# A change to a kernel

A Trainium2 kernel in Tile for eight cores. Each change is traced through the code before it is run; then its result is given, and at the end why.

## The inputs

From the reference program:

~~~python
kernel_name = 'mk_hybrid_d1_jaxref_r8_ef69be'
~~~

The reference program's inputs, by name, type and shape, before any split over the cores:

~~~text
L0_attn_a_hidden_states: bfloat16 [2, 1024, 256]
L0_attn_a_Wq: bfloat16 [256, 256]
L0_attn_a_bq: bfloat16 [256]
L0_attn_a_Wk: bfloat16 [256, 256]
L0_attn_a_bk: bfloat16 [256]
L0_attn_a_Wv: bfloat16 [256, 256]
L0_attn_a_bv: bfloat16 [256]
L0_attn_a_Wo: bfloat16 [256, 256]
L0_attn_a_bo: bfloat16 [256]
L0_attn_b_wq: bfloat16 [256, 256]
L0_attn_b_wk: bfloat16 [256, 64]
L0_attn_b_wv: bfloat16 [256, 64]
L0_attn_b_wo: bfloat16 [256, 256]
L0_ffn_w_gate: bfloat16 [256, 1024]
L0_ffn_w_up: bfloat16 [256, 1024]
L0_ffn_w_down: bfloat16 [1024, 256]
~~~

## The kernel

This version passes the check below.

~~~python
from contextlib import ExitStack, nullcontext
import ml_dtypes
import numpy as np
from concourse import bass, mybir
from concourse.libnrt import (
    PhysicalAddress,
    get_dma_mask_from_physical,
    logical_to_physical_core_id,
)
F32 = mybir.dt.float32
BF16 = mybir.dt.bfloat16
F16 = mybir.dt.float16
I32 = mybir.dt.int32
AF = mybir.ActivationFunctionType
OP = mybir.AluOpType
ENG = mybir.EngineType
P = 128
D = 256
H = 32
HD = 8
EPS = 1e-5
SCALE = 1.0 / float(np.sqrt(8.0))
GROUPS = [list(range(8))]
KVW = 208
def input_shard_spec():
    return {}
def _peer(arm, rank):
    base = arm.logical - arm.logical % 8
    me = int(arm) % 128
    ph = logical_to_physical_core_id(base + rank, arm.node_id_4, trn_type="TRN2") % 128
    return PhysicalAddress.from_phys(ph), get_dma_mask_from_physical(me, ph)
def _split_engines(masks):
    n = 16 // len(masks)
    taken, out = 0, []
    for m in masks:
        free = [e for e in range(16) if (m & ~taken) >> e & 1][:n]
        assert len(free) == n
        s = sum(1 << e for e in free)
        taken |= s
        out.append(s)
    return out, n
def kernel(tc, ins, outs):
    nc = tc.nc
    V, A, G, T, S = nc.vector, nc.scalar, nc.gpsimd, nc.tensor, nc.sync
    x_in = ins["L0_attn_a_hidden_states"]
    out = outs[0]
    bf = ml_dtypes.bfloat16
    j = np.arange(P)[:, None]
    i = np.arange(P)[None, :]
    eye = np.eye(P, dtype=np.float32)
    negd0 = np.where(j < i, -1e10, 0.0).astype(np.float32)
    keep0 = (j >= i).astype(np.float32)
    keep1 = (j < i).astype(np.float32)
    c_tab = nc.inline_tensor(np.concatenate([eye, negd0, keep0, keep1], axis=1).astype(bf), name="ctab")
    c_eyeh = nc.inline_tensor(eye.astype(np.float16), name="eyeh")
    keepw = np.stack([keep1 if (k % 4) > 0 else np.ones_like(keep1) for k in range(8)]).astype(bf)
    c_keepw = nc.inline_tensor(keepw, name="keepw")
    blk = (np.arange(P)[:, None] // HD == np.arange(16)[None, :]).astype(bf)
    c_blk = nc.inline_tensor(blk, name="blk")
    winm = np.zeros((P, 15, P), np.float32)
    winm[:, 7, :] = np.where(i < j, -1e10, 0.0)
    winm[:, 6, :] = np.where(i >= j, -1e10, 0.0)
    c_win = nc.inline_tensor(winm.reshape(P, 15 * P).astype(bf), name="winm")
    jrow = np.tile(np.repeat(3 - np.arange(4), 64), 2).reshape(1, 512)
    c_j = nc.inline_tensor(np.ascontiguousarray(np.broadcast_to(jrow, (P, 512)).astype(np.int32)), name="jtab")
    with ExitStack() as es:
        cp = es.enter_context(tc.sbuf_pool(name="const", bufs=1))
        wp = es.enter_context(tc.sbuf_pool(name="work", bufs=2))
        pp = es.enter_context(tc.sbuf_pool(name="probs", bufs=4))
        ps_s = es.enter_context(tc.psum_pool(name="ps_s", bufs=2))
        ps_m = es.enter_context(tc.psum_pool(name="ps_m", bufs=2))
        ps_pv = es.enter_context(tc.psum_pool(name="ps_pv", bufs=2))
        pid = S.partition_id()
        xt = cp.tile([P, 8, D], BF16, name="xt")
        xrows = x_in[:, :, :].flatten().rearrange("(r f) -> r f", f=D)
        batch_row = (pid // 4) * 1024
        def load_x(s):
            base = ((pid + s) % 4) * 256 + batch_row
            S.dma_start(
                out=xt[:, 2 * s : 2 * s + 2, :],
                in_=xrows[bass.ds(base, 256), :].rearrange("(t p) f -> p t f", p=P),
            )
        def load_w(eng, name, cols):
            t = cp.tile([P, 2, cols], BF16, name="w_" + name)
            eng.dma_start(out=t[:], in_=ins[name].rearrange("(k p) c -> p k c", p=P))
            return t
        def load_col(eng, name):
            t = cp.tile([P, 2], BF16, name="c_" + name)
            with nc.allow_non_contiguous_dma(reason="bias columns"):
                eng.dma_start(out=t[:], in_=ins[name].rearrange("(k p) -> p k", p=P))
            return t
        def load_row(eng, name):
            t = cp.tile([P, D], BF16, name="r_" + name)
            eng.dma_start(out=t[:], in_=ins[name][:].partition_broadcast(P))
            return t
        blkm = cp.tile([P, 16], BF16, name="blkm")
        A.dma_start(out=blkm[:], in_=c_blk[:, :])
        wq = load_w(A, "L0_attn_a_Wq", D)
        own = ((pid) % 4) * 256 + batch_row
        for t in range(2):
            S.dma_start(out=xt[:, t, :], in_=xrows[bass.ds(own + t * P, P), :])
        identh_t = cp.tile([P, P], F16, name="identh")
        S.dma_start(out=identh_t[:], in_=c_eyeh[:, :])
        identh = identh_t[:]
        wk = load_w(S, "L0_attn_a_Wk", D)
        bqc = load_col(S, "L0_attn_a_bq")
        bkc = load_col(S, "L0_attn_a_bk")
        wv = load_w(S, "L0_attn_a_Wv", D)
        bvb = load_row(S, "L0_attn_a_bv")
        load_x(1)
        load_x(2)
        load_x(3)
        xh = cp.tile([64, 4, D], BF16, name="xh")
        S.dma_start(out=xh[:], in_=xrows[bass.ds(pid * 256, 256), :].rearrange("(a p) f -> p a f", p=64))
        bob = load_row(S, "L0_attn_a_bo")
        wg = load_w(S, "L0_ffn_w_gate", 1024)
        wu = load_w(S, "L0_ffn_w_up", 1024)
        wd = cp.tile([P, 2, 4, D], BF16, name="wd")
        S.dma_start(out=wd[:], in_=ins["L0_ffn_w_down"].rearrange("(g p j) c -> p g j c", g=2, p=P))
        jt = cp.tile([P, 512], I32, name="jt")
        S.dma_start(out=jt[:], in_=c_j[:, :])
        wqb0 = load_w(S, "L0_attn_b_wq", D)
        wkb0 = load_w(S, "L0_attn_b_wk", 64)
        wvb = load_w(S, "L0_attn_b_wv", 64)
        ct = cp.tile([P, 4, P], BF16, name="ct")
        S.dma_start(out=ct[:], in_=c_tab[:, :].rearrange("p (a f) -> p a f", a=4))
        ident, nd0, kp0, kp1 = (ct[:, a, :] for a in range(4))
        kpw_t = cp.tile([P, P], BF16, name="kpw_t")
        S.dma_start(out=kpw_t[:], in_=c_keepw[bass.ds(pid, 1), :, :].rearrange("o p f -> (o p) f"))
        woh = cp.tile([P, 2, D], BF16, name="woh")
        wobh = cp.tile([P, 2, D], BF16, name="wobh")
        woa_v = ins["L0_attn_a_Wo"].rearrange("(k i d) n -> i k d n", i=2, d=8)
        wob_v = ins["L0_attn_b_wo"].rearrange("(v c i d) n -> c i v d n", v=8, c=2, i=2)
        for i2 in range(2):
            for c2 in range(2):
                S.dma_start(out=woh[c2 * 64 : c2 * 64 + 64, i2, :], in_=woa_v[i2, c2 * 8 : c2 * 8 + 8])
                S.dma_start(out=wobh[c2 * 64 : c2 * 64 + 64, i2, :], in_=wob_v[c2, i2])
        wz = cp.tile([P, 512], BF16, name="wz")
        V.memset(wz[:], 0.0)
        mhalf = cp.tile([P, 1], F32, name="mhalf")
        G.memset(mhalf[:], -0.5)
        epst = cp.tile([P, 1], F32, name="epst")
        V.memset(epst[:], EPS)
        warm = cp.tile([P, 1], F32, name="warm")
        A.activation(warm[:], epst[:], AF.Sqrt)
        msk = cp.tile([P, 16, 64], BF16, name="msk")
        V.tensor_copy(msk[:], blkm[:].unsqueeze(2).to_broadcast([P, 16, 64]))
        def evac_T(src, n=P, dst=None, tag="xnT"):
            pst = ps_m.tile([P, 2, P], F16, name="ps_t", tag="m")
            for c in range(2):
                newest_T[0] = T.transpose(pst[:, c, :], src[:, c * P : (c + 1) * P], identh)
            if dst is None:
                dst = wp.tile([P, 2, n], F16, name="xT", tag=tag + str(n))[:]
            newest_xT[0] = V.tensor_copy(dst, pst[:, :, 0:n])
            return dst
        xn_pad = [cp.tile([P, D], F16, name="xn_pad%d" % k) for k in range(3)]
        cT_pad = [cp.tile([P, 192], BF16, name="cT_pad%d" % k) for k in range(2)]
        hb_pad = [cp.tile([P, 9 * 64], BF16, name="hb_pad%d" % k) for k in range(2)]
        turn = {"xn": 0, "cT": 0, "hb": 0}
        def padded(kind, tiles):
            turn[kind] += 1
            return tiles[turn[kind] % len(tiles)]
        newest_xn = [None]
        newest_xT = [None]
        newest_aggr = [None]
        newest_T = [None]
        newest_sqrt = [None]
        newest_pow = [None]
        def stats(xa, n):
            st = wp.tile([n, 6], F32, name="st", tag="st")
            V.bn_stats(st[:], xa)
            mv = wp.tile([n, 2], F32, name="mv", tag="mv")
            newest_aggr[0] = V.bn_aggr(mv[:], st[:])
            return mv
        def rstd_pool(mv, n):
            ve = wp.tile([n, 1], F32, name="ve", tag="ve")
            V.tensor_scalar(ve[:], mv[:, 1:2], EPS, None, OP.add)
            r = wp.tile([n, 1], F32, name="r", tag="r")
            newest_pow[0] = G.tensor_tensor(r[:], ve[:], mhalf[0:n, :], OP.pow)
            return r
        def rstd_act(mv, n):
            sd = wp.tile([n, 1], F32, name="sd", tag="sd")
            newest_sqrt[0] = A.activation(sd[:], mv[:, 1:2], AF.Sqrt, bias=epst[0:n])
            r = wp.tile([n, 1], F32, name="ra", tag="ra")
            V.reciprocal(r[:], sd[:])
            return r
        def normed(xa, mv, r, n):
            xn = wp.tile([P, D], F16, name="xn", tag="xn") if n == P else padded("xn", xn_pad)
            newest_xn[0] = V.tensor_scalar(xn[0:n], xa, mv[:, 0:1], r[:], OP.subtract, OP.mult)
            return xn[:]
        KT = [cp.tile([P, 8, P], BF16, name="KT%d" % c) for c in range(2)]
        VA = cp.tile([P, 8, H, 9], BF16, name="VA")
        QB = [[cp.tile([P, 16, P], BF16, name="QB%d%d" % (h, c)) for c in range(2)] for h in range(2)]
        xbo = cp.tile([64, 4, D], F32, name="xbo")
        def expand_q(dst, q, tok, n=16):
            for a in range(0, 16, n):
                ins_ = V.tensor_tensor(dst[:, a : a + n, tok], q[:, tok].unsqueeze(1).to_broadcast([P, n, 64]),
                                       msk[:, a : a + n], OP.mult)
            return ins_
        HALF = (slice(0, 64), slice(64, P))
        def proj_q(t, xnT, c, eng, ps=None):
            psq = (ps or ps_m).tile([P, P], F32, name="psq", tag="s" if ps else "m")
            for kt in range(2):
                T.matmul(psq[:], wq[:, kt, c * P : (c + 1) * P], xnT[:, kt, :], start=kt == 0, stop=kt == 1)
            qs = wp.tile([P, P], BF16, name="qs", tag="qs")
            if eng is A:
                A.activation(qs[:], psq[:], AF.Identity, bias=bqf[:, c : c + 1])
            else:
                V.tensor_scalar(qs[:], psq[:], bqf[:, c : c + 1], None, OP.add)
            return qs
        def proj_k(t, xnT, cs):
            psk = ps_m.tile([P, 2, P], F32, name="psk", tag="m")
            for c in cs:
                for kt in range(2):
                    newest_proj[0] = T.matmul(psk[:, c, :], wk[:, kt, c * P : (c + 1) * P], xnT[:, kt, :],
                             start=kt == 0, stop=kt == 1)
            for c in cs:
                V.tensor_scalar(KT[c][:, t, :], psk[:, c, :], bkf[:, c : c + 1], None, OP.add)
        def proj_v(t, xnT):
            psv = ps_m.tile([P, D], F32, name="psv", tag="m")
            for kt in range(2):
                newest_proj[0] = T.matmul(psv[:], xnT[:, kt, :], wv[:, kt, :], start=kt == 0, stop=kt == 1)
            newest_v[0] = V.tensor_tensor(VA[:, t, :, 0:8], psv[:].rearrange("p (h d) -> p h d", d=8),
                            bvb[:].rearrange("p (h d) -> p h d", d=8), OP.add)
        newest_proj = [None]
        newest_v = [None]
        bqf = cp.tile([P, 2], F32, name="bqf")
        bkf = cp.tile([P, 2], F32, name="bkf")
        newest = [None]
        newest_cT = [None]
        newest_c = [None]
        newest_pv = [None]
        late = [None]
        def scores(u):
            sp = ps_s.tile([P, 1024], F32, name="sp", tag="s")
            neg = u["neg"]
            for b in range(2):
                q = u["q"](b)
                dst = sp[:, b * 512 : b * 512 + 512]
                if len(q.shape) == 3:
                    qdst = dst.rearrange("p (h t) -> p h t", h=q.shape[1])
                else:
                    qdst = dst.rearrange("p (v h t) -> p v h t", v=q.shape[1], h=q.shape[2])
                newest[0] = T.matmul(qdst, u["kt"], q, start=True, stop=neg is None)
                if neg is not None:
                    T.matmul(dst.rearrange("p (h t) -> p h t", t=64), ident,
                             neg.unsqueeze(1).to_broadcast([P, 8, 64]), start=False, stop=True)
            u["pr"] = pp.tile([P, 1024], BF16, name="pr", tag="p")
            A.activation(u["pr"][:], sp[:], AF.Exp, scale=SCALE)
            if u["keep"] is not None:
                pr3 = u["pr"][:].rearrange("p (h t) -> p h t", t=64)
                V.tensor_tensor(pr3, pr3, u["keep"].unsqueeze(1).to_broadcast([P, 16, 64]), OP.mult)
        def weigh(u):
            for k in range(8):
                newest_pv[0] = T.matmul(u["out"](k), u["pr"][:, k * P : (k + 1) * P], u["v"](k),
                         start=u["first"] and k == 0, stop=u["last"], skip_group_check=True)
        def keep_warm(n):
            wps = ps_pv.tile([P, 512], F32, name="warm_ps", tag="pv")
            with tc.issue_after(newest[0].ins):
                for _ in range(n):
                    newest[0] = T.matmul(wps[:], ident, QB[0][0][:, 0:4, :].rearrange("p h t -> p (h t)"),
                                         start=True, stop=True)
        pending = []
        chains = []
        near_end = [False]
        def advance():
            room = 420
            for ch in list(chains):
                if ch not in chains or (near_end[0] and ch["urgent"] != "late"):
                    continue
                ch["wait"] -= 1
                if ch["wait"] <= 0 and (ch["cost"] <= room or ch["urgent"]):
                    room -= ch["cost"]
                    with tc.issue_after(newest[0].ins):
                        step = next(ch["gen"], None)
                    if step is None:
                        chains.remove(ch)
                    else:
                        ch["wait"], ch["cost"] = step
        def finish(*names):
            while any(not names or ch["name"] in names for ch in chains):
                for ch in chains[::-1]:
                    if ch in chains and next(ch["gen"], None) is None:
                        chains.remove(ch)
        lock = [None]
        def hold(me):
            while lock[0] is not None and lock[0] is not me:
                yield 1, 0
            lock[0] = me
        def push(u, lag=2):
            if u is not None:
                scores(u)
                pending.append(u)
            while len(pending) > (lag if u is not None else 0):
                w = pending.pop(0)
                weigh(w)
                if w["after"] is not None:
                    name, gen, urgent = w["after"]()
                    chains.append(dict(name=name, gen=gen(urgent), urgent=urgent, cost=0, wait=0))
            if u is not None:
                advance()
            else:
                last = chains.pop()["gen"]
                ch = chains.pop()
                while ch["wait"] < 50:
                    ch["wait"], ch["cost"] = next(ch["gen"])
                late[0] = ch["gen"]
                with tc.high_priority():
                    newest[0] = newest_pv[0]
                    keep_warm(3)
                    next(last)
                    next(last)
                    newest[0] = newest_c[0]
                    keep_warm(2)
                    with tc.issue_after(newest_cT[0].ins):
                        next(late[0])
                    next(last)
                    with tc.issue_after(newest_xn[0].ins), tc.issue_after(newest[0].ins):
                        finish()
                    keep_warm(5)
                    for _ in last:
                        pass
        rl_all = cp.tile([P, 8, 16], F32, name="rl_all")
        def attn_out(n, parts, w, xres):
            rl = rl_all[:, n, :]
            cx = wp.tile([P, 16, 8], BF16, name="cxh", tag="cxh")
            for sl, pv in parts:
                V.reciprocal(rl[sl, :], pv[:, :, 8])
            for sl, pv in parts:
                V.tensor_tensor(cx[sl], pv[:, :, 0:8], rl[sl, :].unsqueeze(2).to_broadcast([pv.shape[0], 16, 8]), OP.mult)
            yield 2, 70
            pst = ps_m.tile([P, P], BF16, name="ps_c", tag="m")
            newest_c[0] = T.transpose(pst[:], cx[:].rearrange("p h d -> p (h d)"), ident)
            cT = padded("cT", cT_pad)
            newest_cT[0] = V.tensor_copy(cT[:, 0:P], pst[:])
            yield 1, 260
            pso = ps_m.tile([P, D], F32, name="pso", tag="m")
            for i2 in range(2):
                newest[0] = T.matmul(pso[:], cT[:, i2 * 64 : i2 * 64 + P], w[:, i2, :], start=i2 == 0, stop=i2 == 1)
            x1 = wp.tile([64, D], F32, name="x1", tag="x1", bufs=4)
            V.tensor_tensor(x1[:], pso[0:64], xres, OP.add)
            return x1
        def ln_T(x1, dst=None, final=False):
            mv = stats(x1, 64)
            r = rstd_act(mv, 64) if final else rstd_pool(mv, 64)
            if not final:
                yield 1, 0
            xn = normed(x1, mv, r, 64)
            yield 4 if final else 3, 130
            return evac_T(xn, 64, dst)
        def send_flag(after):
            flat = rl_all[:].rearrange("p a b -> p (a b)")
            cl = cp.tile([P, P], F32, name="flag_cl")
            G.tensor_scalar(cl[:], flat, 1e-30, 1e25, OP.max, OP.min)
            eq = cp.tile([P, P], BF16, name="flag_eq")
            V.tensor_tensor(eq[:], cl[:], flat, OP.is_equal)
            cnt = ps_pv.tile([P, P], F32, name="flag_cnt", tag="pv")
            T.matmul(cnt[:], ones[:], eq[:], start=True, stop=True)
            junk = cp.tile([1, P], F32, name="flag_junk")
            sm = cp.tile([1, 1], F32, name="flag_sum")
            with tc.issue_after(after.ins):
                A.activation(junk[:], cnt[0:1, :], AF.Identity, accum_out=sm[:])
            A.activation(flag[:], sm[:].to_broadcast([1, 32]), AF.Copy, scale=-1.0, bias=float(P * P))
            to_rank0(flag[:], flags[:])
        bad = cp.tile([1, 1], I32, name="bad")
        def count_flags():
            tot = cp.tile([1, 4], F32, name="tot")
            G.tensor_tensor(tot[:], flags[:, 0:4, 0], flags[:, 4:8, 0], OP.add)
            G.tensor_tensor(tot[:, 0:2], tot[:, 0:2], tot[:, 2:4], OP.add)
            G.tensor_tensor(tot[:, 0:1], tot[:, 0:1], tot[:, 1:2], OP.add)
            G.tensor_copy(bad[:], tot[:, 0:1])
        wg4 = wg[:].rearrange("p k (g q j) -> p k g j q", g=2, j=4)
        wu4 = wu[:].rearrange("p k (g q j) -> p k g j q", g=2, j=4)
        def final_ffn(x1, hT, dst):
            with tc.issue_after(newest_xT[0].ins):
                next(late[0])
            gu = [[ps_m.tile([P, 4, 64], F32, name=n, tag="m")[:] for n in ("pg", "pu")]]
            gu.append([ps_s.tile([P, 4, 64], F32, name=n, tag="s")[:] for n in ("pg", "pu")])
            shape = dict(ga=4, hh=4, ke=4, mx=2, mn=2, lo=3)
            tiles = {n: wp.tile([P, 2, w, 64], I32 if n == "ke" else F32, name=n, tag=n) for n, w in shape.items()}
            both = wp.tile([P, 2, 2, 4, 64], BF16, name="th", tag="th")
            sets = []
            for g in range(2):
                for dst_ps, w4 in zip(gu[g], (wg4, wu4)):
                    for jj in range(4):
                        for kt in range(2):
                            newest[0] = T.matmul(dst_ps[:, jj, :], w4[:, kt, g, jj, :], hT[:, kt, :],
                                                 start=kt == 0, stop=kt == 1)
                sets.append({n: t[:, g] for n, t in tiles.items()})
                sets[g].update(hb=both[:, 0, g], mk=both[:, 1, g], kf=tiles["ke"][:, g].bitcast(F32))
            hb = padded("hb", hb_pad)
            steps = (
                lambda g, s: A.activation(s["ga"], gu[g][0], AF.Silu),
                lambda g, s: V.tensor_tensor(s["hh"], s["ga"], gu[g][1], OP.mult),
                lambda g, s: V.scalar_tensor_tensor(s["ke"], s["hh"].bitcast(I32), 0x7FFFFFFC,
                                                    jt[:, 0:256].rearrange("p (j q) -> p j q", j=4),
                                                    OP.bitwise_and, OP.bitwise_or),
                lambda g, s: A.activation(s["hb"], s["hh"], AF.Copy),
                lambda g, s: V.tensor_tensor(s["mx"], s["kf"][:, 0:2], s["kf"][:, 2:4], OP.max),
                lambda g, s: V.tensor_tensor(s["mn"], s["kf"][:, 0:2], s["kf"][:, 2:4], OP.min),
                lambda g, s: V.tensor_tensor(s["lo"][:, 0], s["mx"][:, 0], s["mx"][:, 1], OP.min),
                lambda g, s: V.tensor_tensor(s["lo"][:, 1], s["mn"][:, 0], s["mn"][:, 1], OP.max),
                lambda g, s: V.tensor_tensor(s["lo"][:, 2], s["lo"][:, 0], s["lo"][:, 1], OP.max),
                lambda g, s: V.tensor_tensor(s["mk"], s["kf"], s["lo"][:, 2].unsqueeze(1).to_broadcast([P, 4, 64]),
                                             OP.is_ge),
                lambda g, s: V.tensor_tensor(hb[:, (1 - g) * 256 : (2 - g) * 256].rearrange("p (j q) -> p j q", j=4),
                                             s["hb"], s["mk"], OP.mult),
            )
            order = ((0, 0), (0, 1), (1, 0), (2, 0), (3, 0), (1, 1), (4, 0), (5, 0), (2, 1), (3, 1), (6, 0), (7, 0),
                     (4, 1), (5, 1), (8, 0), (6, 1), (9, 0), (7, 1), (10, 0), (8, 1), (9, 1), (10, 1))
            prev = None
            for n, g in order:
                if n == 0:
                    silu = steps[n](g, sets[g])
                elif n == 3:
                    steps[n](g, sets[g])
                else:
                    with tc.issue_after(prev.ins) if prev is not None else nullcontext():
                        prev = steps[n](g, sets[g])
                if (n, g) == (1, 0):
                    send_flag(silu)
                    with tc.issue_after(newest[0].ins):
                        for _ in late[0]:
                            pass
                if (n, g) == (3, 1):
                    count_flags()
                    keep_warm(6)
            pd = ps_m.tile([P, D], F32, name="pd", tag="m")
            for g in range(2):
                for jj in range(4):
                    m = g * 4 + jj
                    o = (1 - g) * 256 + jj * 64
                    T.matmul(pd[:], hb[:, o : o + P], wd[:, g, jj, :], start=m == 0, stop=m == 7)
            lock[0] = None
            V.tensor_tensor(dst, pd[0:64], x1, OP.add)
        def ffn(x1, dst, final=False, urgent=False):
            hT = yield from ln_T(x1, final=final)
            yield from hold(hT)
            if final:
                final_ffn(x1, hT, dst)
                return
            pg = ps_m.tile([P, 2, 4, 64], F32, name="pg", tag="m")
            pu = ps_m.tile([P, 2, 4, 64], F32, name="pu", tag="m")
            fl = lambda t: t[:].rearrange("p g j q -> p (g j q)")
            new = lambda name, dt=F32: wp.tile([P, 2, 4, 64], dt, name=name, tag=name)
            ga = new("ga")
            for dst_ps, w4 in ((pg, wg4), (pu, wu4)):
                for g in range(2):
                    if not urgent or (dst_ps is pg and g == 0):
                        yield 1, 260
                    for jj in range(4):
                        for kt in range(2):
                            T.matmul(dst_ps[:, g, jj, :], w4[:, kt, g, jj, :], hT[:, kt, :],
                                          start=kt == 0, stop=kt == 1)
                if dst_ps is pg:
                    th = new("th")
                    A.activation(fl(th), fl(pg), AF.Tanh, scale=0.5)
                    V.scalar_tensor_tensor(fl(ga), fl(th), 1.0, fl(pg), OP.add, OP.mult)
            lock[0] = None
            hh = new("hh")
            V.tensor_tensor(fl(hh), fl(ga), fl(pu), OP.mult)
            ke = new("ke", I32)
            V.scalar_tensor_tensor(fl(ke), fl(hh).bitcast(I32), 0x7FFFFFFC, jt[:], OP.bitwise_and, OP.bitwise_or)
            kf = ke[:].bitcast(F32)
            mx = wp.tile([P, 2, 2, 64], F32, name="mx", tag="mx")
            V.tensor_tensor(mx[:], kf[:, :, 0:2, :], kf[:, :, 2:4, :], OP.max)
            mn = wp.tile([P, 2, 2, 64], F32, name="mn", tag="mn")
            V.tensor_tensor(mn[:], kf[:, :, 0:2, :], kf[:, :, 2:4, :], OP.min)
            lo = wp.tile([P, 3, 2, 64], F32, name="lo", tag="lo")
            V.tensor_tensor(lo[:, 0], mx[:, :, 0, :], mx[:, :, 1, :], OP.min)
            V.tensor_tensor(lo[:, 1], mn[:, :, 0, :], mn[:, :, 1, :], OP.max)
            V.tensor_tensor(lo[:, 2], lo[:, 0], lo[:, 1], OP.max)
            if urgent == "late":
                yield 99, 0
            mk = new("mk")
            V.tensor_tensor(mk[:], kf, lo[:, 2].unsqueeze(2).to_broadcast([P, 2, 4, 64]), OP.is_ge)
            if urgent == "late":
                yield 99, 0
            hb = padded("hb", hb_pad)
            V.tensor_tensor(hb[:, 0:512], fl(hh), fl(mk), OP.mult)
            if urgent == "late":
                yield 99, 0
                pd = ps_pv.tile([P, D], F32, name="pd", tag="pv")
                for m in range(8):
                    newest[0] = T.matmul(pd[:], hb[:, m * 64 : m * 64 + P], wd[:, m // 4, m % 4, :],
                                         start=m == 0, stop=m == 7)
                y = wp.tile([64, D], F32, name="x1", tag="x1", bufs=4)
                A.activation(y[:], pd[0:64], AF.Copy, scale=0.5)
                G.tensor_tensor(dst, y[:], x1, OP.add)
                return
            yield 6, 0
            yield from hold(hT)
            pd = ps_m.tile([P, D], F32, name="pd", tag="m")
            for m in range(8):
                if m % 2 == 0 and m > 0 and not urgent:
                    yield 1, 260
                mm = T.matmul(pd[:], hb[:, m * 64 : m * 64 + P], wd[:, m // 4, m % 4, :], start=m == 0, stop=m == 7)
            if late[0] is not None:
                newest[0] = mm
            lock[0] = None
            if late[0] is not None:
                y = wp.tile([64, D], F32, name="x1", tag="x1", bufs=4)
                with tc.issue_after(newest_sqrt[0].ins):
                    A.activation(y[:], pd[0:64], AF.Copy, scale=0.5)
                G.tensor_tensor(dst, y[:], x1, OP.add)
            else:
                V.scalar_tensor_tensor(dst, pd[0:64], 0.5, x1, OP.mult, OP.add)
        wps0 = ps_pv.tile([P, 512], F32, name="warm_ps", tag="pv")
        warm_mm = [None]
        def warm_up(n):
            with tc.issue_after(warm_mm[0].ins) if warm_mm[0] is not None else nullcontext():
                for _ in range(n):
                    warm_mm[0] = T.matmul(wps0[:], wz[:, 0:P], wz[:], start=True, stop=True)
        warm_up(10)
        mv0 = stats(xt[:, 0, :], P)
        r0 = rstd_act(mv0, P)
        xn0 = normed(xt[:, 0, :], mv0, r0, P)
        with tc.issue_after(newest_sqrt[0].ins):
            A.activation(warm[:], epst[:], AF.Exp)
        with tc.issue_after(newest_aggr[0].ins):
            mv1 = stats(xt[:, 1, :], P)
        r1 = rstd_pool(mv1, P)
        V.tensor_copy(bqf[:], bqc[:])
        V.tensor_copy(bkf[:], bkc[:])
        with tc.issue_after(warm_mm[0].ins):
            xT0 = evac_T(xn0, P)
        with tc.issue_after(newest_xT[0].ins):
            xn1 = normed(xt[:, 1, :], mv1, r1, P)
        warm_mm[0] = newest_T[0]
        warm_up(2)
        dve = newest_xn[0]
        qs0, psk0 = [], []
        for c in range(2):
            with tc.issue_after(warm_mm[0].ins):
                qs0.append(proj_q(0, xT0, c, A, ps_s if c else None))
                psk0.append((ps_s if c else ps_m).tile([P, P], F32, name="psk0", tag="s" if c else "m"))
                for kt in range(2):
                    warm_mm[0] = T.matmul(psk0[c][:], wk[:, kt, c * P : (c + 1) * P], xT0[:, kt, :],
                                          start=kt == 0, stop=kt == 1)
            if c == 0:
                with tc.issue_after(dve.ins):
                    dve = V.tensor_scalar(KT[c][:, 0, :], psk0[c][:], bkf[:, c : c + 1], None, OP.add)
            else:
                A.activation(KT[c][:, 0, :], psk0[c][:], AF.Identity, bias=bkf[:, c : c + 1])
            with tc.issue_after(dve.ins):
                dve = expand_q(QB[0][c], qs0[c], HALF[0], 8)
        warm_up(3)
        newest[0] = warm_mm[0]
        V.memset(VA[:, 0, :, 8:9], 1.0)
        V.memset(VA[:, 1:8, :, 8:9], 1.0)
        tile_T = {}
        order = {}
        def prep(t):
            if t == 1:
                xn = xn1
            else:
                mv = stats(xt[:, t, :], P)
                r = rstd_pool(mv, P)
                xn = normed(xt[:, t, :], mv, r, P)
            xT = evac_T(xn, P, tag="xnT1" if t == 1 else "xnT")
            tile_T[t] = xT
            mms = [newest_T[0]]
            proj_k(t, xT, (0, 1))
            mms.append(newest_proj[0])
            proj_v(t, xT)
            order[t] = mms
        wqb = cp.tile([P, 2, 2, P], BF16, name="wqb")
        wkb = cp.tile([P, 2, P], BF16, name="wkb")
        kv_own = [cp.tile([P, KVW], BF16, name="kv_own%d" % h) for h in range(2)]
        kv_in = [cp.tile([P, 3, KVW], BF16, name="kv_in%d" % h) for h in range(2)]
        x2 = cp.tile([64, 4, D], F32, name="x2")
        XT2 = [cp.tile([P, 2, P], F16, name="XT2_%d" % h) for h in range(2)]
        QB2 = [[cp.tile([P, 16, P], BF16, name="QC%d%d" % (h, c)) for c in range(2)] for h in range(2)]
        gath = [cp.tile([64, 8, D], BF16, name="gath%d" % k) for k in range(4)]
        flag = cp.tile([1, 32], F32, name="flag")
        flags = cp.tile([1, 8, 32], F32, name="flags")
        ones = cp.tile([P, P], BF16, name="ones")
        def prep_rest():
            for h in range(2):
                G.memset(kv_own[h][:], 1.0)
            for k in range(3):
                G.memset(xn_pad[k][64:P, :], 0.0)
            for k in range(2):
                G.memset(cT_pad[k][:, P:], 0.0)
                G.memset(hb_pad[k][:, 512:], 0.0)
            with tc.issue_after(newest_pow[0].ins):
                for k in range(4):
                    G.tensor_tensor(xbo[:, k, :], xh[:, k, :], bob[0:64, :], OP.add)
                for kt in range(2):
                    for t in range(2):
                        G.tensor_copy(
                            wqb[:, kt, t, :].rearrange("p (i v d) -> p i v d", i=2, d=8),
                            wqb0[:, kt, :].rearrange("p (v t i d) -> p t i v d", t=2, i=2, d=8)[:, t],
                        )
                for u in range(2):
                    G.tensor_copy(wkb[:, :, u * 64 : u * 64 + 64], wkb0[:])
                for gt in gath:
                    G.memset(gt[:], 0.0)
            G.memset(flags[:], 0.0)
            G.memset(ones[:], 1.0)
        def exchange_kv(h):
            with tc.collective(replica_groups=GROUPS, shared_outs=[kv_in[h][:]], sems=1, alternate_barrier_sems=True) as cc:
                for arm in tc.SwitchCoreId([ENG.Pool], n=128):
                    me = arm.logical % 8
                    b, r = me // 4, me % 4
                    peers = [(s, _peer(arm, b * 4 + (r - s) % 4)) for s in (1, 2, 3)]
                    masks, n = _split_engines([m for _, (_, m) in peers])
                    cc.remote_dma_fused([
                        bass.RemoteDMATransfer(
                            dma_engine_mask=mk, srcs=[kv_own[h][:]],
                            dsts=[bass.Dst(kv_in[h][:, s - 1, :], rid=pa.rid, pnc=pa.pnc, write_sem=cc.sems[0].sem)],
                            alu_op=bass.HOSTGEN_ALU_COPY,
                        )
                        for (s, (pa, _)), mk in zip(peers, masks)
                    ])
                cc.wait_inc(cc.sems[0], 3 * n, acquire=[kv_in[h][:]])
        def to_rank0(src, dst):
            with tc.collective(replica_groups=GROUPS, shared_outs=[dst], sems=1, alternate_barrier_sems=True) as cc:
                for arm in tc.SwitchCoreId([ENG.Pool], n=128):
                    me = arm.logical % 8
                    pa, mask = _peer(arm, 0)
                    cc.remote_dma_fused([
                        bass.RemoteDMATransfer(
                            dma_engine_mask=mask, srcs=[src],
                            dsts=[bass.Dst(dst[:, me, :], rid=pa.rid, pnc=pa.pnc, write_sem=cc.sems[0].sem)],
                            alu_op=bass.HOSTGEN_ALU_COPY,
                        )
                    ])
                    if me == 0:
                        base = arm.logical - me
                        n = 0
                        for rr in range(8):
                            phs = logical_to_physical_core_id(base + rr, arm.node_id_4, trn_type="TRN2") % 128
                            n += bin(get_dma_mask_from_physical(phs, int(arm) % 128)).count("1")
                        cc.wait_inc(cc.sems[0], n, acquire=[dst])
        def send_out(h, src):
            to_rank0(src, gath[h][:])
            ov = out[:, :, :].flatten().rearrange("(k p f) -> p k f", k=8, p=256)
            S.dma_start(out=ov[h * 64 : h * 64 + 64], in_=gath[h][:])
        def kv_b(h):
            xT = XT2[h]
            ps = ps_m.tile([P, 512], F32, name="pskv", tag="m")
            for kt in range(2):
                T.matmul(ps[:, 0:P], wkb[:, kt, :], xT[:, kt, :], start=kt == 0, stop=kt == 1)
            for kt in range(2):
                T.matmul(ps[:, P : P + 64], xT[:, kt, :], wvb[:, kt, :], start=kt == 0, stop=kt == 1)
            V.tensor_copy(kv_own[h][:, 0:P], ps[:, 0:P])
            V.tensor_copy(kv_own[h][:, P : P + 72].rearrange("p (v e) -> p v e", e=9)[:, :, 0:8],
                          ps[:, P : P + 64].rearrange("p (v d) -> p v d", d=8))
            exchange_kv(h)
        def q_b(k):
            h, tok = k // 2, HALF[k % 2]
            psq = ps_m.tile([P, 2, 64], F32, name="psq2", tag="m")
            for c in range(2):
                for kt in range(2):
                    T.matmul(psq[:, c, :], wqb[:, kt, c, :], XT2[h][:, kt, tok], start=kt == 0, stop=kt == 1)
            qs = wp.tile([P, 2, 64], BF16, name="qs2", tag="qs2")
            V.tensor_copy(qs[:], psq[:])
            for c in range(2):
                V.tensor_tensor(QB2[h][c][:, :, tok], qs[:, c, :].unsqueeze(1).to_broadcast([P, 16, 64]), msk[:], OP.mult)
        def units_a(k, t, pv):
            h, tok = k // 2, HALF[k % 2]
            for c in range(2):
                yield dict(
                    q=lambda b, c=c: QB[h][c][:, b * 8 : b * 8 + 8, tok],
                    kt=KT[c][:, t, :],
                    v=lambda j, c=c: VA[:, t, c * 16 + 2 * j : c * 16 + 2 * j + 2, :].rearrange("p h e -> p (h e)"),
                    out=lambda j, c=c: pv[:, c * 8 + j, :],
                    first=t == 0 and c == 0, last=t == 7, neg=None, keep=None,
                    after=(lambda: (("a", k), lambda urgent: after_a(k, pv, urgent), k == 3)) if t == 7 and c == 1 else None,
                )
        def after_a(k, pv, urgent):
            h, tok = k // 2, HALF[k % 2]
            x1 = yield from attn_out(k, [(HALF[0], pv[0:64, :, 0:9]), (HALF[1], pv[64:P, :, 9:18])], woh, xbo[:, k, :])
            yield from ffn(x1[:], x2[:, k, :], urgent=urgent)
            yield from ln_T(x2[:, k, :], XT2[h][:, :, tok])
            if k % 2 == 1:
                yield 1, 200
                finish(("a", k - 1))
                kv_b(h)
            yield 1, 130
            q_b(k)
        def new_pv():
            return ps_pv.tile([P, 16, 18], F32, name="pv", tag="pv")
        pva = [new_pv(), new_pv()]
        def push_after(u, *mms):
            with ExitStack() as st:
                for m in mms:
                    st.enter_context(tc.issue_after(m.ins))
                push(u)
        for t in range(4):
            if t > 0:
                prep(t + 2)
            for k in range(2):
                for c, u in enumerate(units_a(k, t, pva[k])):
                    mms = []
                    if t == 0 and k == 0 and c == 0:
                        mms = [newest[0]]
                    if t > 0 and k == 1:
                        mms = [order[t + 1][c]]
                    push_after(u, *mms)
                    if t == 0 and c == 1 - k:
                        if k == 0:
                            with tc.issue_after(dve.ins):
                                dve = expand_q(QB[0][0], qs0[0], HALF[1])
                            with tc.issue_after(dve.ins), tc.issue_after(newest[0].ins):
                                proj_v(0, xT0)
                            with tc.issue_after(newest_v[0].ins):
                                dve = expand_q(QB[0][1], qs0[1], HALF[1])
                        else:
                            with tc.issue_after(dve.ins), tc.issue_after(newest[0].ins):
                                prep(1)
                                prep(2)
        prep(6)
        prep(7)
        prep_rest()
        for k in range(2):
            if k == 1:
                for c in range(2):
                    qs1 = proj_q(1, tile_T[1], c, V)
                    expand_q(QB[1][c], qs1, HALF[0])
                    expand_q(QB[1][c], qs1, HALF[1])
            for t in range(4, 8):
                for c, u in enumerate(units_a(k, t, pva[k])):
                    mms = []
                    if k == 0 and t < 7 and t > 3:
                        mms = [order[t + 1][c]]
                    push_after(u, *mms)
        for k in range(2, 4):
            pv = new_pv()
            for t in range(8):
                for u in units_a(k, t, pv):
                    push(u)
        pvb = [ps_pv.tile([P, 2, 16, 9], F32, name="pvb%d" % h, tag="pv") for h in range(2)]
        def units_b(k, kh, slot, first, last):
            h, tok = k // 2, HALF[k % 2]
            src = kv_own[kh][:] if slot == 0 else kv_in[kh][:, slot - 1, :]
            va = src[:, P : P + 72].rearrange("p (v e) -> p v e", e=9)
            keep = None
            if slot == 0 and kh <= h:
                keep = (kp0 if kh == h else kp1)[:, tok]
            elif slot == 3 and h == 0 and kh == 1:
                keep = kpw_t[:, tok]
            neg = None
            for c in range(2):
                qv = QB2[h][c][:].rearrange("p (i v) t -> p v i t", i=2)
                yield dict(
                    q=lambda b, qv=qv: qv[:, b * 4 : b * 4 + 4, :, tok],
                    kt=src[:, 0:P], v=lambda j: va[:, j, :],
                    out=lambda j, c=c: pvb[h][:, k % 2, c * 8 + j, :],
                    first=first and c == 0, last=last, neg=neg, keep=keep,
                    after=(lambda: (("b", k), lambda urgent: after_b(k, urgent), "late" if k == 2 else False)) if last and c == 1 else None,
                )
        def after_b(k, urgent):
            x3 = yield from attn_out(4 + k, [(slice(0, P), pvb[k // 2][:, k % 2])], wobh, x2[:, k, :])
            ob = wp.tile([64, D], BF16, name="ob", tag="ob")
            yield from ffn(x3[:], ob[:], final=k == 3, urgent=urgent)
            send_out(k, ob[:])
        started = set()
        for k, kh in ((0, 0), (1, 0), (2, 0), (0, 1), (1, 1), (2, 1), (3, 0), (3, 1)):
            for n, slot in enumerate((1, 2, 3, 0) if kh == 0 else (0, 1, 2, 3)):
                finish(("a", k), ("a", 0), ("a", 1))
                if kh == 1:
                    finish(("a", 2), ("a", 3))
                for c, u in enumerate(units_b(k, kh, slot, k // 2 not in started, kh == 1 and n == 3)):
                    near_end[0] = k == 3 and kh == 1 and 2 * n + c > 4
                    push(u)
                started.add(k // 2)
        push(None)
        nbad = nc.values_load(bad[0:1, 0:1], min_val=0, max_val=8 * P * P)
        def run(gen):
            try:
                while True:
                    next(gen)
            except StopIteration as e:
                return e.value
        late[0] = None
        with tc.If(nbad > 0, preferred_fallthrough_block=False):
            kts = cp.tile([P, 2, 1024], BF16, name="f_kts")
            qts = cp.tile([P, 2, 1024], BF16, name="f_qts")
            vas = cp.tile([P, 8, D], BF16, name="f_vas")
            x2f = cp.tile([64, 16, D], F32, name="f_x2")
            xf = cp.tile([P, D], BF16, name="f_x")
            xfh = cp.tile([64, 2, D], BF16, name="f_xh")
            xbf = cp.tile([64, 2, D], F32, name="f_xb")
            qe = cp.tile([P, 16, P], BF16, name="f_qe")
            ssb = cp.tile([P, 1024], F32, name="f_s")
            pf = cp.tile([P, 1024], BF16, name="f_p")
            pT = cp.tile([P, 8, P], BF16, name="f_pT")
            mxf = cp.tile([P, 1], F32, name="f_mx")
            lsum = cp.tile([P, H], F32, name="f_l")
            cxf = cp.tile([P, H, 8], BF16, name="f_cx")
            cTf = cp.tile([P, 2, P], BF16, name="f_cT")
            obf = cp.tile([64, D], BF16, name="f_ob")
            xTf = cp.tile([P, 2, P], F16, name="f_xT")
            win = cp.tile([P, 15 * P], BF16, name="f_win")
            S.dma_start(out=win[:], in_=c_win[:, :])
            wof = load_w(S, "L0_attn_a_Wo", D)
            wobf = load_w(S, "L0_attn_b_wo", D)
            def safe_rows(t, n_chunk, kt, v, head, masked, w, res):
                pvf = ps_pv.tile([P, H, 8], F32, name="f_pv", tag="pv")
                for c in range(2):
                    for u in range(2):
                        V.tensor_tensor(qe[:, :, HALF[u]],
                                        qts[:, c, bass.ds(t * P + u * 64, 64)].unsqueeze(1).to_broadcast([P, 16, 64]),
                                        msk[:], OP.mult)
                    for p in range(16):
                        h = head(16 * c + p)
                        sp = ps_s.tile([P, 1024], F32, name="f_sp", tag="s")
                        for b in range(2):
                            T.matmul(sp[:, b * 512 : b * 512 + 512], qe[:, p, :],
                                     kts[:, kt(c), b * 512 : b * 512 + 512], start=True, stop=True)
                        if masked:
                            V.tensor_tensor(ssb[:], sp[:], win[:, bass.ds((7 - t) * P, 1024)], OP.add)
                        else:
                            V.tensor_copy(ssb[:], sp[:])
                        V.tensor_reduce(mxf[:], ssb[:], mybir.AxisListType.X, OP.max)
                        V.tensor_scalar(mxf[:], mxf[:], -SCALE, None, OP.mult)
                        A.activation(pf[:], ssb[:], AF.Exp, bias=mxf[:], scale=SCALE, accum_out=lsum[:, h : h + 1])
                        pst = ps_m.tile([P, 8, P], BF16, name="f_pst", tag="m")
                        for kk in range(8):
                            T.transpose(pst[:, kk, :], pf[:, kk * P : (kk + 1) * P], ident)
                        V.tensor_copy(pT[:], pst[:])
                        for kk in range(8):
                            T.matmul(pvf[:, h, :], pT[:, kk, :], v(kk, h), start=kk == 0, stop=kk == 7)
                V.reciprocal(lsum[:], lsum[:])
                V.tensor_tensor(cxf[:], pvf[:], lsum[:].unsqueeze(2).to_broadcast([P, H, 8]), OP.mult)
                psc = ps_m.tile([P, 2, P], BF16, name="f_psc", tag="m")
                for c in range(2):
                    T.transpose(psc[:, c, :], cxf[:].rearrange("p h d -> p (h d)")[:, c * P : (c + 1) * P], ident)
                V.tensor_copy(cTf[:], psc[:])
                outs_ = []
                for a in range(2):
                    pso = ps_m.tile([64, D], F32, name="f_pso", tag="m")
                    for kk in range(2):
                        T.matmul(pso[:], cTf[:, kk, HALF[a]], w[:, kk, :], start=kk == 0, stop=kk == 1)
                    x1 = wp.tile([64, D], F32, name="x1", tag="x1", bufs=4)
                    V.tensor_tensor(x1[:], pso[:], res(a), OP.add)
                    outs_.append(x1)
                return outs_
            def store_proj(t, dst, wt, bias, n_c):
                for c in range(n_c):
                    psq = ps_m.tile([P, P], F32, name="f_psq", tag="m")
                    for kk in range(2):
                        T.matmul(psq[:], wt(kk, c), xTf[:, kk, :], start=kk == 0, stop=kk == 1)
                    d = dst[:, c, bass.ds(t * P, P)]
                    if bias is None:
                        V.tensor_copy(d, psq[:])
                    else:
                        V.tensor_scalar(d, psq[:], bias[:, c : c + 1], None, OP.add)
            with tc.For_i(0, 2, 1) as b:
                with tc.For_i(0, 8, 1) as t:
                    S.dma_start(out=xf[:], in_=xrows[bass.ds(b * 1024 + t * P, P), :])
                    mv = stats(xf[:], P)
                    r = rstd_pool(mv, P)
                    evac_T(normed(xf[:], mv, r, P), P, xTf[:])
                    store_proj(t, qts, lambda kk, c: wq[:, kk, c * P : (c + 1) * P], bqf, 2)
                    store_proj(t, kts, lambda kk, c: wk[:, kk, c * P : (c + 1) * P], bkf, 2)
                    psv = ps_m.tile([P, D], F32, name="f_psv", tag="m")
                    for kk in range(2):
                        T.matmul(psv[:], xTf[:, kk, :], wv[:, kk, :], start=kk == 0, stop=kk == 1)
                    V.tensor_tensor(vas[:, bass.ds(t, 1), :].rearrange("p o f -> p (o f)"), psv[:], bvb[:], OP.add)
                with tc.For_i(0, 8, 1) as t:
                    S.dma_start(out=xfh[:], in_=xrows[bass.ds(b * 1024 + t * P, P), :].rearrange("(a p) f -> p a f", p=64))
                    for a in range(2):
                        V.tensor_tensor(xbf[:, a, :], xfh[:, a, :], bob[0:64, :], OP.add)
                    x1s = safe_rows(t, 2, lambda c: c, lambda kk, h: vas[:, kk, h * 8 : h * 8 + 8], lambda q: q, False,
                                    wof, lambda a: xbf[:, a, :])
                    for a in range(2):
                        run(ffn(x1s[a][:], x2f[:, bass.ds(2 * t + a, 1), :].rearrange("p o f -> p (o f)")))
                with tc.For_i(0, 8, 1) as t:
                    for a in range(2):
                        run(ln_T(x2f[:, bass.ds(2 * t + a, 1), :].rearrange("p o f -> p (o f)"), xTf[:, :, HALF[a]]))
                    store_proj(t, qts, lambda kk, c: wqb[:, kk, c, :], None, 2)
                    store_proj(t, kts, lambda kk, c: wkb[:, kk, :], None, 1)
                    psv = ps_m.tile([P, 64], F32, name="f_psv", tag="m")
                    for kk in range(2):
                        T.matmul(psv[:], xTf[:, kk, :], wvb[:, kk, :], start=kk == 0, stop=kk == 1)
                    V.tensor_copy(vas[:, bass.ds(t, 1), 0:64].rearrange("p o f -> p (o f)"), psv[:])
                with tc.For_i(0, 8, 1) as t:
                    x1s = safe_rows(t, 2, lambda c: 0, lambda kk, h: vas[:, kk, (h // 4) * 8 : (h // 4) * 8 + 8],
                                    lambda q: 4 * (q % 8) + 2 * (q // 16) + (q % 16) // 8, True, wobf,
                                    lambda a: x2f[:, bass.ds(2 * t + a, 1), :].rearrange("p o f -> p (o f)"))
                    for a in range(2):
                        run(ffn(x1s[a][:], obf[:]))
                        S.dma_start(out=out[:, :, :].flatten().rearrange("(r f) -> r f", f=D)[
                            bass.ds(b * 1024 + t * P + a * 64, 64), :], in_=obf[:])
~~~

## The check

Each version is built for the chip and then run in the instruction-level simulator with its race detector on. The run must end, and the outputs must be finite and agree with the reference within bounds. A version can fail by a data race, a semaphore race, a deadlock, NaN or inf, wrong values, a read of memory that it has not written, or a refusal by the build. The simulator fills memory that was never written with NaN and refuses most reads of bytes that still belong to an earlier tile. Tile gives a tile its slot at its first write; tiles of one tag take their slots in the order in which the code first writes them, while other ready work may be reordered; a deadlock over slots is found when the kernel is built.

## Change 1, to the kernel above

~~~diff
--- before.py
+++ after.py
@@ -145,12 +145,12 @@
         A.activation(warm[:], epst[:], AF.Sqrt)
         msk = cp.tile([P, 16, 64], BF16, name="msk")
         V.tensor_copy(msk[:], blkm[:].unsqueeze(2).to_broadcast([P, 16, 64]))
-        def evac_T(src, n=P, dst=None, tag="xnT"):
+        def evac_T(src, n=P, dst=None, tag="xnT", bufs=2):
             pst = ps_m.tile([P, 2, P], F16, name="ps_t", tag="m")
             for c in range(2):
                 newest_T[0] = T.transpose(pst[:, c, :], src[:, c * P : (c + 1) * P], identh)
             if dst is None:
-                dst = wp.tile([P, 2, n], F16, name="xT", tag=tag + str(n))[:]
+                dst = wp.tile([P, 2, n], F16, name="xT", tag=tag + str(n), bufs=bufs)[:]
             newest_xT[0] = V.tensor_copy(dst, pst[:, :, 0:n])
             return dst
         xn_pad = [cp.tile([P, D], F16, name="xn_pad%d" % k) for k in range(3)]
@@ -557,13 +557,15 @@
                 mv = stats(xt[:, t, :], P)
                 r = rstd_pool(mv, P)
                 xn = normed(xt[:, t, :], mv, r, P)
-            xT = evac_T(xn, P, tag="xnT1" if t == 1 else "xnT")
+            xT = evac_T(xn, P, tag="xnT1" if t == 1 else "xnTp", bufs=2 if t == 1 else 4)
             tile_T[t] = xT
             mms = [newest_T[0]]
             proj_k(t, xT, (0, 1))
             mms.append(newest_proj[0])
-            proj_v(t, xT)
             order[t] = mms
+        def values(t):
+            with tc.issue_after(newest[0].ins):
+                proj_v(t, tile_T[t])
         wqb = cp.tile([P, 2, 2, P], BF16, name="wqb")
         wkb = cp.tile([P, 2, P], BF16, name="wkb")
         kv_own = [cp.tile([P, KVW], BF16, name="kv_own%d" % h) for h in range(2)]
@@ -699,6 +701,8 @@
                     if t > 0 and k == 1:
                         mms = [order[t + 1][c]]
                     push_after(u, *mms)
+                    if t > 0 and k == 0 and c == 0:
+                        values(t)
                     if t == 0 and c == 1 - k:
                         if k == 0:
                             with tc.issue_after(dve.ins):
@@ -726,6 +730,8 @@
                     if k == 0 and t < 7 and t > 3:
                         mms = [order[t + 1][c]]
                     push_after(u, *mms)
+                    if k == 0 and c == 0:
+                        values(t)
         for k in range(2, 4):
             pv = new_pv()
             for t in range(8):
@@ -783,7 +789,7 @@
             xf = cp.tile([P, D], BF16, name="f_x")
             xfh = cp.tile([64, 2, D], BF16, name="f_xh")
             xbf = cp.tile([64, 2, D], F32, name="f_xb")
-            qe = cp.tile([P, 16, P], BF16, name="f_qe")
+            qe = QB[0][0]
             ssb = cp.tile([P, 1024], F32, name="f_s")
             pf = cp.tile([P, 1024], BF16, name="f_p")
             pT = cp.tile([P, 8, P], BF16, name="f_pT")
~~~

### Trace

1. The diff, hunk by hunk.
 - `evac_T` gains `bufs=2` and passes it to the `wp.tile` for `xT` (SBUF, tag `tag + str(n)`).
 - `prep` uses tag `xnTp` with 4 slots for t = 2..7. t = 1 keeps `xnT1` with 2. `proj_v(t, xT)` leaves `prep`.
 - New `values(t)` runs `proj_v(t, tile_T[t])` under `issue_after(newest[0].ins)`. It touches PSUM tag `m` and `VA[:, t, :, 0:8]`.
 - In the first unit loop `values(t)` follows the push for t > 0, k == 0, c == 0.
 - In the second unit loop `values(t)` follows the push for k == 0, c == 0.
 - In the fallback `qe` becomes `QB[0][0]` in place of its own `f_qe` tile.

2. Tags and slots. The default of 2 equals the pool's `bufs=2`, so callers that give no count keep their old number: `xnT128` (now only `xT0`), `xnT64` and the fallback. `xnT1128` holds one tile. `xnTp128` is always asked for with 4, so no tag has two counts. A per-tile `bufs` already appears in the passing code in `tag="x1", bufs=4`.

3. Are four slots enough for six tiles that now live longer? In code order: prep(1) and prep(2) run at t = 0, k = 1, c = 0. Then comes prep(3), with values(1); prep(4), with values(2); prep(5), with values(3); prep(6); prep(7). Then values(4) to values(7) run inside the second loop.
 - Tiles 2, 3, 4 and 5 take slots 0 to 3.
 - Tile 6 needs slot 0. The readers of tile 2 are `proj_k` in prep(2) and the matmuls of values(2), both written before prep(6).
 - Tile 7 needs slot 1. The last reader of tile 3 is values(3), in the t = 3 trip, also before prep(7).
 - Tiles 4 to 7 then stay live until their `values`, exactly four.
 No slot waits on an instruction that stands later in the code. With three slots tile 6 would have taken tile 3's slot and tile 7 tile 4's, whose reader comes later; with four this does not arise.

4. Is `VA[:, t]` read before `proj_v` writes it? `weigh` reads it through `u["v"]`, and `push` keeps two units pending.
 - First trip, t = 1: push of (t1, k0, c0) appends it and weighs (t0, k1, c0). Then values(1) is traced. The next push, (t1, k0, c1), weighs (t0, k1, c1). Only the push of (t1, k1, c0) weighs (t1, k0, c0), after values(1).
 - Middle trip, t = 4 in the second loop: push (4, c0), values(4), push (4, c1), push (5, c0). The last weighs (4, c0), after values(4).
 - Last trip, t = 7: push (7, c0), values(7), push (7, c1); (7, c0) is weighed at the first push of k = 1.
 Tile derives the dependency from traced order, so each weigh waits for the vector add. Values 1, 2, 3 come from the first loop and 4 to 7 from the second; 0 is still the explicit `proj_v(0, xT0)`. All eight are covered, and the ninth column is set by the two `V.memset(VA...)` lines. Later query rows k = 1, 2 and 3 read the same data after it is complete.

5. Could the new ordering edge close a cycle? `newest[0]` is at that moment the latest score matmul, or a later matmul of an earlier chain; it stands before `values(t)` in the code. The scores at (t, 0, 0) need `KT[c][:, t, :]` from prep(t) and a `ps_s` slot freed by an earlier `A.activation(... AF.Exp ...)`. None of these needs psv(t).
 The edges `order[t + 1][c]` for k = 1 name prep(t + 1), whose instructions also stand earlier: at t = 1 this is prep(2), and at t = 3 prep(4). In the second loop t = 4 names prep(5) and t = 6 prep(7). `order[t]` still has two entries, the last transpose and the last `proj_k` matmul, captured before any `values` changes `newest_proj`.

6. PSUM tag `m` has two slots and is written in code order. Around t = 1 the sequence is ps_t(3), psk(3), psv(1), ps_t(4), psk(4), psv(2). Each is evacuated by a vector instruction belonging to its own step before the code moves on. psv(1) waits for a score matmul, and ps_t(4) may wait behind psv(1); that delays work but every wait points backwards. The first attention chain is appended only when (t7, k0, c1) is weighed, which is after values(7), so no chain holds an `m` slot among these. In the build this ordering gives no cycle.
 The psv tile is [128, 256] fp32, 1 KiB, one bank of its own; its `start=kt == 0` clears bits only in that bank, as the Trainium skill's PSUM page describes for `first_mm`. No other open group shares the bank.

7. Operands. `proj_v` is unchanged: fp16 and bf16 SBUF operands into PSUM, then a vector add with one PSUM input and one SBUF input. The PSUM page permits one PSUM tensor input for a VectorE instruction. `tile_T[t]` is set in `prep` before each use; `tile_T[1]` also serves `proj_q(1, ...)` from its own tag, so nothing overwrites it.

8. Does the alias `qe = QB[0][0]` destroy something still needed? Shape [P, 16, P] and BF16 match. The main path reads `QB[0][0]` in `units_a` for k = 0 and 1 and in `keep_warm`. All of those calls end by `push(None)`, before `tc.If`. The fallback calls `ffn` with `final` False and `late[0] = None`, hence neither `final_ffn` nor `keep_warm`. Its reads of `QB` are only those through `qe`. Before each group of 16 head matmuls, `for u in range(2)` writes both token halves of all 16 heads, so no old query data survives.
 The next vector write against earlier PE reads is a tracked write-after-read on one tile, across c. `QB00` is the only tile of its name in the const pool, which stays open to the end, so no later tile owns its bytes. This suspicion finds no failing access.

9. Space per partition: `xnTp128` adds 4 × 512 = 2048 bytes. Removing `f_qe` frees 16 × 128 × 2 = 4096 bytes. The net is 2048 bytes less, so the build has no new pressure.

10. Weighing. The riskiest new access is the late read of `tile_T[4]` and `tile_T[5]` after prep(6) and prep(7) have claimed slots; `bufs=2 if t == 1 else 4` closes it, because tiles 6 and 7 fall on the slots of 2 and 3. The second is `weigh` on `VA[:, t]`, closed by the lag of 2 in `push`. The values computed are unchanged. The forecast is a pass, with a small remainder for unseen slot behaviour in the builder.

Verdict before the run: it passes the check (chance of passing: 90 in 100).

### Result

The version passed the check.

## Why change 1 passed

A near version deadlocked:

~~~text
concourse.bass_interp.DeadlockException: Deadlock detected!
Tile xT_454 (needed by I-455, InstTensorCopy from kernel.py::154) is waiting for a slot of tag 'xnT128' of pool 'work' (bufs=2); all of that tag's slots are held by xT_341, xT_376.
Tile xn_627 (needed by I-628, InstTensorScalarPtr from kernel.py::189) is waiting for a slot of tag 'xn' (without tag= or offset=, a tile's tag is its name) of pool 'work' (bufs=2); all of that tag's slots are held by xn_527, xn_605.
Tile pr_544 (needed by I-545, InstActivation from kernel.py::249) is waiting for a slot of tag 'p' of pool 'probs' (bufs=4); all of that tag's slots are held by pr_466, pr_483, pr_496, pr_509.
[cut]
~~~

From that version to this one:

~~~diff
--- before.py
+++ after.py
@@ -146,10 +146,10 @@
         msk = cp.tile([P, 16, 64], BF16, name="msk")
         V.tensor_copy(msk[:], blkm[:].unsqueeze(2).to_broadcast([P, 16, 64]))
-        def evac_T(src, n=P, dst=None, tag="xnT"):
+        def evac_T(src, n=P, dst=None, tag="xnT", bufs=2):
             pst = ps_m.tile([P, 2, P], F16, name="ps_t", tag="m")
             for c in range(2):
                 newest_T[0] = T.transpose(pst[:, c, :], src[:, c * P : (c + 1) * P], identh)
             if dst is None:
-                dst = wp.tile([P, 2, n], F16, name="xT", tag=tag + str(n))[:]
+                dst = wp.tile([P, 2, n], F16, name="xT", tag=tag + str(n), bufs=bufs)[:]
             newest_xT[0] = V.tensor_copy(dst, pst[:, :, 0:n])
             return dst
@@ -558,5 +558,5 @@
                 r = rstd_pool(mv, P)
                 xn = normed(xt[:, t, :], mv, r, P)
-            xT = evac_T(xn, P, tag="xnT1" if t == 1 else "xnT")
+            xT = evac_T(xn, P, tag="xnT1" if t == 1 else "xnTp", bufs=2 if t == 1 else 4)
             tile_T[t] = xT
             mms = [newest_T[0]]
@@ -790,5 +790,5 @@
             xfh = cp.tile([64, 2, D], BF16, name="f_xh")
             xbf = cp.tile([64, 2, D], F32, name="f_xb")
-            qe = cp.tile([P, 16, P], BF16, name="f_qe")
+            qe = QB[0][0]
             ssb = cp.tile([P, 1024], F32, name="f_s")
             pf = cp.tile([P, 1024], BF16, name="f_p")
~~~

The place most likely to break is `xT`, because moving `proj_v` out of `prep` makes each tile live until `values(t)`.

In the near version tiles 2 and up shared tag `xnT128` with `xT0`, at `bufs=2`. The message names no t, but its ids do: counting each tile and instruction in code order gives a step of 35 from the `xT` of tile 2 to that of tile 3 and of 78 from tile 3 to tile 4, exactly the steps from `xT_341` to `xT_376` to `xT_454`. So the waiting tile is tile 4 and the holders are tiles 2 and 3. Tile 4 needs tile 2's slot, whose last reader is `values(2)`, written after `prep(4)`.

That reader could not overtake: tag `m` is first written in code order, ps_t(4), psk(4), psv(2). psk(4) needs `xT` of tile 4, whose copy waits for the slot. So psv(2) waited behind psk(4), and tile 2 never came free. The `xn` and `pr` lines follow. ps_t(5) stands behind psv(2) on tag `m`, so the transposes that read the `xn` tiles of t = 5 and 6 cannot run and the `xn` of tile 7 finds no slot. Without psv(2), `VA[:, 2]` is unwritten, so the four `pr` tiles of t = 2 cannot be weighed.

`"xnT1" if t == 1 else "xnTp", bufs=2 if t == 1 else 4`, carried through by `bufs=bufs`, prevents this; the last differing line, `qe = QB[0][0]`, touches none of these tags and only saves space. Tiles 2 to 5 take free slots; 6 and 7 reuse those of 2 and 3, whose readers `values(2)` and `values(3)` stand before `prep(6)`.

The deciding rule, stated with the check, is that tiles of one tag are first written in code order.

On a chip. No chip run of this version is shown, and a pass in the simulator leaves that open.

The trace in hindsight. Step 3 decided it: six tiles against four slots, with the last reader of tiles 2 and 3 placed before `prep(6)` and `prep(7)`. Step 6 supplied the order on tag `m` that turns a late reader into a cycle. The result settles the doubt about the builder's slots for `xnTp128` and about the build's space. Whether the fallback with `qe = QB[0][0]` was executed is not shown; step 8 rests on the code alone.

To carry over. When a tile's last reader is moved later in the code, count the tiles of its tag first written before that reader, and check whether the reader needs a slot of another tag that stands in line behind the blocked write.
